# Expert-record storage retyped: packed weight records, their DRAM scratch and the slot tiles that read them back

A Trainium2 kernel in Tile, reviewed for correctness before it was run.

## The reference

~~~python
import numpy as np
import jax
import jax.numpy as jnp
def _softmax(x, axis=-1):
    return jax.nn.softmax(x, axis=axis)
def _gelu(x):
    return jax.nn.gelu(x, approximate=True)
def _silu(x):
    return jax.nn.silu(x)
def _sigmoid(x):
    return jax.nn.sigmoid(x)
def _layernorm(x, axis=-1, eps=1e-05):
    m = jnp.mean(x, axis=axis, keepdims=True)
    v = jnp.var(x, axis=axis, keepdims=True)
    return (x - m) / jnp.sqrt(v + eps)
def _scatter_add(tgt, idx, src, axis=0):
    return tgt.at[idx].add(src)
def _segment_sum(src, seg, n):
    return jax.ops.segment_sum(src, seg, n)
kernel_name = 'mk_recurrent_d1_jaxref_r8_0623eb'
def setup_inputs(seed: int=0):
    np.random.seed(seed)
    _w = jnp.asarray
    def _L0_attn_setup():
        import jax, jax.numpy as jnp
        import numpy as np
        B, S, H = (8, 128, 128)
        HEADS = 8
        HD = H // HEADS
        LAMBDA_INIT = 0.8
        LN_EPS = 1e-05
        key = jax.random.key(seed)
        ks = jax.random.split(key, 16)
        xavier = float(np.sqrt(6.0 / (H + H)))
        inp = {'hidden_states': jax.random.normal(ks[0], (B, S, H), dtype=jnp.float32), 'Wq': jax.random.uniform(ks[1], (H, H), jnp.float32, -xavier, xavier), 'bq': jnp.zeros((H,), jnp.float32), 'Wk': jax.random.uniform(ks[2], (H, H), jnp.float32, -xavier, xavier), 'bk': jnp.zeros((H,), jnp.float32), 'Wv': jax.random.uniform(ks[3], (H, H), jnp.float32, -xavier, xavier), 'bv': jnp.zeros((H,), jnp.float32), 'Wo': jax.random.uniform(ks[4], (H, H), jnp.float32, -xavier, xavier), 'bo': jnp.zeros((H,), jnp.float32), 'lambda_q1': 0.02 * jax.random.normal(ks[5], (HD,), jnp.float32), 'lambda_k1': 0.02 * jax.random.normal(ks[6], (HD,), jnp.float32), 'lambda_q2': 0.02 * jax.random.normal(ks[7], (HD,), jnp.float32), 'lambda_k2': 0.02 * jax.random.normal(ks[8], (HD,), jnp.float32), 'ln_w': jnp.ones((H,), jnp.float32), 'ln_b': jnp.zeros((H,), jnp.float32)}
        return inp
    _L0_attn_in = _L0_attn_setup()
    def _L0_ffn_setup():
        import jax, jax.numpy as jnp
        import numpy as np
        HIDDEN = 128
        NUM_EXPERTS = 8
        TOP_K = 2
        B, S = (2, 256)
        key = jax.random.key(seed)
        k1, k2, k3, k4, k5 = jax.random.split(key, 5)
        d, dff, E = (HIDDEN, 4 * HIDDEN, NUM_EXPERTS)
        x = jax.random.normal(k1, (B, S, d), dtype=jnp.float32)
        W1 = jax.random.normal(k2, (E, d, dff), dtype=jnp.float32) * (1.0 / np.sqrt(d))
        b1 = jax.random.normal(k3, (E, dff), dtype=jnp.float32) * 0.01
        W2 = jax.random.normal(k4, (E, dff, d), dtype=jnp.float32) * (1.0 / np.sqrt(dff))
        b2 = jax.random.normal(k5, (E, d), dtype=jnp.float32) * 0.01
        return {'x': x, 'W1': W1, 'b1': b1, 'W2': W2, 'b2': b2}
    _L0_ffn_in = _L0_ffn_setup()
    _d = {'L0_attn_hidden_states': _L0_attn_in['hidden_states'], 'L0_attn_Wq': _L0_attn_in['Wq'], 'L0_attn_bq': _L0_attn_in['bq'], 'L0_attn_Wk': _L0_attn_in['Wk'], 'L0_attn_bk': _L0_attn_in['bk'], 'L0_attn_Wv': _L0_attn_in['Wv'], 'L0_attn_bv': _L0_attn_in['bv'], 'L0_attn_Wo': _L0_attn_in['Wo'], 'L0_attn_bo': _L0_attn_in['bo'], 'L0_attn_lambda_q1': _L0_attn_in['lambda_q1'], 'L0_attn_lambda_k1': _L0_attn_in['lambda_k1'], 'L0_attn_lambda_q2': _L0_attn_in['lambda_q2'], 'L0_attn_lambda_k2': _L0_attn_in['lambda_k2'], 'L0_attn_ln_w': _L0_attn_in['ln_w'], 'L0_attn_ln_b': _L0_attn_in['ln_b'], 'L0_ffn_W1': _L0_ffn_in['W1'], 'L0_ffn_b1': _L0_ffn_in['b1'], 'L0_ffn_W2': _L0_ffn_in['W2'], 'L0_ffn_b2': _L0_ffn_in['b2']}
    _x0 = _d['L0_attn_hidden_states']
    _d['L0_attn_hidden_states'] = jax.random.normal(jax.random.fold_in(jax.random.key(seed), 1), (8, 512, 128), dtype=_x0.dtype)
    del _x0
    return _d
def reference(L0_attn_hidden_states, L0_attn_Wq, L0_attn_bq, L0_attn_Wk, L0_attn_bk, L0_attn_Wv, L0_attn_bv, L0_attn_Wo, L0_attn_bo, L0_attn_lambda_q1, L0_attn_lambda_k1, L0_attn_lambda_q2, L0_attn_lambda_k2, L0_attn_ln_w, L0_attn_ln_b, L0_ffn_W1, L0_ffn_b1, L0_ffn_W2, L0_ffn_b2):
    def _L0_attn_ref(hidden_states, Wq, bq, Wk, bk, Wv, bv, Wo, bo, lambda_q1, lambda_k1, lambda_q2, lambda_k2, ln_w, ln_b):
        import jax, jax.numpy as jnp
        import numpy as np
        B, S, H = (8, 128, 128)
        HEADS = 8
        HD = H // HEADS
        LAMBDA_INIT = 0.8
        LN_EPS = 1e-05
        b, s, h = hidden_states.shape
        q = hidden_states @ Wq + bq
        k = hidden_states @ Wk + bk
        v = hidden_states @ Wv + bv
        q = q.reshape(b, s, HEADS, HD).transpose(0, 2, 1, 3)
        k = k.reshape(b, s, HEADS, HD).transpose(0, 2, 1, 3)
        v = v.reshape(b, s, HEADS, HD).transpose(0, 2, 1, 3)
        scores = jnp.einsum('bhqd,bhkd->bhqk', q, k) / jnp.sqrt(jnp.float32(HD))
        attn = jax.nn.softmax(scores, axis=-1)
        half = HEADS // 2
        v1 = jnp.concatenate([v[:, :half], v[:, :half]], axis=1)
        v2 = jnp.concatenate([v[:, half:], v[:, half:]], axis=1)
        out1 = jnp.einsum('bhqk,bhkd->bhqd', attn, v1)
        out2 = jnp.einsum('bhqk,bhkd->bhqd', attn, v2)
        lam1 = jnp.exp(jnp.sum(lambda_q1 * lambda_k1))
        lam2 = jnp.exp(jnp.sum(lambda_q2 * lambda_k2))
        lam = lam1 - lam2 + LAMBDA_INIT
        attn_out = out1 - lam * out2
        attn_out = attn_out.transpose(0, 2, 1, 3).reshape(b, s, h)
        mu = jnp.mean(attn_out, axis=-1, keepdims=True)
        var = jnp.var(attn_out, axis=-1, keepdims=True)
        normed = (attn_out - mu) / jnp.sqrt(var + LN_EPS) * ln_w + ln_b
        attn_out = (1.0 - LAMBDA_INIT) * normed
        return attn_out @ Wo + bo
    def _L0_ffn_ref(x, W1, b1, W2, b2):
        import jax, jax.numpy as jnp
        import numpy as np
        HIDDEN = 128
        NUM_EXPERTS = 8
        TOP_K = 2
        B, S = (2, 256)
        Bm, Sm, d = x.shape
        E = W1.shape[0]
        x_flat = x.reshape(-1, d)
        h = jnp.mod(x_flat[:, :TOP_K].sum(axis=1).astype(jnp.int32), E)
        sel = jnp.stack([h, jnp.mod(h + 1, E)], axis=1)
        def step(acc, params):
            e, W1e, b1e, W2e, b2e = params
            w = jnp.any(sel == e, axis=1).astype(x.dtype) / TOP_K
            y = jnp.maximum(x_flat @ W1e + b1e, 0.0) @ W2e + b2e
            return (acc + w[:, None] * y, None)
        init = jnp.zeros_like(x_flat)
        out_flat, _ = jax.lax.scan(step, init, (jnp.arange(E), W1, b1, W2, b2))
        return out_flat.reshape(Bm, Sm, d)
    x = L0_attn_hidden_states
    xn = _layernorm(x, axis=-1)
    s = _L0_attn_ref(xn, L0_attn_Wq, L0_attn_bq, L0_attn_Wk, L0_attn_bk, L0_attn_Wv, L0_attn_bv, L0_attn_Wo, L0_attn_bo, L0_attn_lambda_q1, L0_attn_lambda_k1, L0_attn_lambda_q2, L0_attn_lambda_k2, L0_attn_ln_w, L0_attn_ln_b)
    g = _silu(_L0_ffn_ref(xn, L0_ffn_W1, L0_ffn_b1, L0_ffn_W2, L0_ffn_b2))
    x = x + s * g
    return x
_drawn_inputs = setup_inputs
def setup_inputs(seed=0):
    import zlib
    import numpy as np
    out = dict(_drawn_inputs(seed))
    spreads = {'L0_attn_bq': (0.0, 0.8),
     'L0_attn_bk': (0.0, 2.0),
     'L0_attn_bv': (0.0, 0.1),
     'L0_attn_bo': (0.0, 0.301),
     'L0_attn_ln_w': (1.0, 0.6),
     'L0_attn_ln_b': (0.0, 0.8)}
    factors = {'L0_attn_lambda_q1': 64.0,
     'L0_attn_lambda_k1': 45.911,
     'L0_attn_lambda_q2': 64.0,
     'L0_attn_lambda_k2': 64.0,
     'L0_ffn_b1': 42.798,
     'L0_ffn_b2': 31.351}
    for name, (base, spread) in spreads.items():
        noise = np.random.default_rng([zlib.crc32(name.encode()), seed]).standard_normal(out[name].shape)
        drawn = base * np.exp(spread * noise) if base else spread * noise
        out[name] = jnp.asarray(drawn.astype(out[name].dtype))
    for name, factor in factors.items():
        out[name] = (out[name] * factor).astype(out[name].dtype)
    return out
~~~

## The kernel before

This version produced NaN or inf:

~~~text
NonfiniteError: rec0_786 has 2046 nan elements, 0.7774501459143969%
~~~

~~~python
from collections import deque
from contextlib import ExitStack
import concourse.bass as bass
import concourse.tile as tile
from concourse import bass_utils, mybir
from concourse.masks import make_identity
from concourse._compat import with_exitstack
F32 = mybir.dt.float32
F16 = mybir.dt.float16
BF = mybir.dt.bfloat16
I32 = mybir.dt.int32
AF = mybir.ActivationFunctionType
ALU = mybir.AluOpType
AX = mybir.AxisListType
PSUM = bass.MemoryType.PSUM
P = 128
NB = 8
S = 512
D = 128
NH = 8
HD = 16
NJ = 4
NT = NB * NJ
E = 8
FF = 512
NFC = FF // P
EPS = 1e-5
LAMBDA_INIT = 0.8
NU = (NT * P + E * (P - 1)) // P
NUP = 40
XS = 256.0
WS = 256.0
HS = XS * WS
REC = 2 * FF + 2 * FF + 2 * NFC + 2 * D
@with_exitstack
def kernel_body(
    ctx: ExitStack,
    tc: tile.TileContext,
    x, Wq, bq, Wk, bk, Wv, bv, Wo, bo, lq1, lk1, lq2, lk2, ln_w, ln_b,
    W1, b1, W2, b2, out,
):
    nc = tc.nc
    scr_q = nc.dram_tensor("scr_q", [NB, 6, P, S], BF, kind="Internal").ap()
    scr_k = nc.dram_tensor("scr_k", [NB, 6, P, S], BF, kind="Internal").ap()
    scr_m = nc.dram_tensor("scr_m", [NB, 2, NH * NJ, P], BF, kind="Internal").ap()
    scr_x = nc.dram_tensor("scr_x", [NT * P, D], F32, kind="Internal").ap()
    scr_y = nc.dram_tensor("scr_y", [NU * P, D], F32, kind="Internal").ap()
    scr_e = nc.dram_tensor("scr_e", [E + 1, P, REC], F16, kind="Internal").ap()
    cst = ctx.enter_context(tc.tile_pool(name="cst", bufs=1))
    res = ctx.enter_context(tc.tile_pool(name="res", bufs=1))
    wk2 = ctx.enter_context(tc.tile_pool(name="wk2", bufs=2))
    wk3 = ctx.enter_context(tc.tile_pool(name="wk3", bufs=3))
    epool = ctx.enter_context(tc.tile_pool(name="epool", bufs=10))
    wpool = ctx.enter_context(tc.tile_pool(name="wpool", bufs=3))
    p_sc = ctx.enter_context(tc.tile_pool(name="p_sc", bufs=2, space=PSUM))
    p_mx = ctx.enter_context(tc.tile_pool(name="p_mx", bufs=2, space=PSUM))
    p_av = ctx.enter_context(tc.tile_pool(name="p_av", bufs=1, space=PSUM))
    p_h = ctx.enter_context(tc.tile_pool(name="p_h", bufs=1, space=PSUM))
    p_m = ctx.enter_context(tc.tile_pool(name="p_m", bufs=2, space=PSUM))
    def mtile(name, shape=None, dt=F32):
        return p_m.tile(shape or [P, 512], dt, tag="m", name=name)
    def const(name, shape, dt=F32):
        return cst.tile(shape, dt, tag=name, name=name)
    s_sb = res.tile([P, NT, D], F32, tag="s_sb", name="s_sb")
    xt = {}
    def load_x(b):
        xt[b] = wk3.tile([P, NJ, D], F32, tag="xin", name=f"xin{b}", bufs=4)
        nc.sync.dma_start(xt[b], x[b].rearrange("(p j) d -> p j d", j=NJ))
    load_x(0)
    wq_sb = const("wq_sb", [P, D])
    wk_sb = const("wk_sb", [P, D])
    wv_sb = const("wv_sb", [P, D])
    wo_sb = const("wo_sb", [P, D])
    nc.scalar.dma_start(wq_sb, Wq)
    nc.scalar.dma_start(wk_sb, Wk)
    qkb = const("qkb", [P, 2])
    nc.scalar.dma_start(qkb[:, 0:1], bq.rearrange("(p o) -> p o", o=1))
    nc.scalar.dma_start(qkb[:, 1:2], bk.rearrange("(p o) -> p o", o=1))
    lam_in = const("lam_in", [P, 4, HD])
    for i, l in enumerate((lq1, lk1, lq2, lk2)):
        nc.scalar.dma_start(lam_in[:, i, :], l.partition_broadcast(P))
    nc.scalar.dma_start(wv_sb, Wv)
    bv_bc = const("bv_bc", [P, D])
    nc.scalar.dma_start(bv_bc, bv.partition_broadcast(P))
    load_x(1)
    nc.sync.dma_start(wo_sb, Wo)
    lnwb = const("lnwb", [P, 2])
    nc.sync.dma_start(lnwb[:, 0:1], ln_w.rearrange("(p o) -> p o", o=1))
    nc.sync.dma_start(lnwb[:, 1:2], ln_b.rearrange("(p o) -> p o", o=1))
    bo_bc = const("bo_bc", [P, D])
    nc.sync.dma_start(bo_bc, bo.partition_broadcast(P))
    for b in range(2, 4):
        load_x(b)
    b1row = const("b1row", [E * NFC, P])
    nc.sync.dma_start(b1row, b1.rearrange("e (c p) -> (e c) p", p=P))
    ident = const("ident", [P, P])
    make_identity(nc, ident)
    ident16 = const("ident16", [P, P], BF)
    nc.vector.tensor_copy(ident16, ident)
    iota_i = const("iota_i", [P, P], I32)
    nc.gpsimd.iota(iota_i, pattern=[[1, P]], base=0, channel_multiplier=0)
    iota_f = const("iota_f", [P, P])
    nc.vector.tensor_copy(iota_f, iota_i)
    pid_i = const("pid_i", [P, 1], I32)
    nc.gpsimd.iota(pid_i, pattern=[[0, 1]], base=0, channel_multiplier=1)
    pid_f = const("pid_f", [P, 1])
    nc.vector.tensor_copy(pid_f, pid_i)
    upper = const("upper", [P, P], BF)
    nc.vector.tensor_scalar(upper, iota_f, pid_f, None, op0=ALU.is_gt)
    ones16 = const("ones16", [P, P], BF)
    nc.vector.memset(ones16, 1.0)
    mhalf = const("mhalf", [P, NT])
    nc.gpsimd.memset(mhalf, -0.5)
    wqp = const("wqp", [P, HD, NH])
    wkp = const("wkp", [P, HD, NH])
    nc.vector.tensor_scalar(
        wqp, wq_sb.rearrange("p (h d) -> p d h", d=HD), 0.25, None, op0=ALU.mult
    )
    nc.vector.tensor_copy(wkp, wk_sb.rearrange("p (h d) -> p d h", d=HD))
    wqp = wqp.rearrange("p d h -> p (d h)")
    wkp = wkp.rearrange("p d h -> p (d h)")
    identp = const("identp", [P, HD, NH])
    nc.vector.tensor_copy(identp, ident.rearrange("p (h d) -> p d h", d=HD))
    pb = mtile("ps_b")
    nc.tensor.matmul(
        pb[:, :2], lhsT=identp.rearrange("p d h -> p (d h)"), rhs=qkb, start=True, stop=True
    )
    qkbp = const("qkbp", [P, 2])
    nc.vector.tensor_scalar(qkbp[:, 0:1], pb[:, 0:1], 0.25, None, op0=ALU.mult)
    nc.vector.tensor_copy(qkbp[:, 1:2], pb[:, 1:2])
    lprod = const("lprod", [P, 2, HD])
    for i in range(2):
        nc.vector.tensor_mul(lprod[:, i, :], lam_in[:, 2 * i, :], lam_in[:, 2 * i + 1, :])
    lsum = const("lsum", [P, 2])
    nc.vector.tensor_reduce(lsum, lprod, AX.X, ALU.add)
    lexp = const("lexp", [P, 2])
    nc.scalar.activation(lexp, lsum, AF.Exp)
    nlam = const("nlam", [P, 1])
    nc.vector.tensor_sub(nlam, lexp[:, 1:2], lexp[:, 0:1])
    nc.vector.tensor_scalar(nlam, nlam, LAMBDA_INIT, None, op0=ALU.subtract)
    wvm = const("wvm", [P, D // 2])
    nc.vector.scalar_tensor_tensor(
        wvm, wv_sb[:, D // 2:], nlam, wv_sb[:, :D // 2], op0=ALU.mult, op1=ALU.add
    )
    bvm = const("bvm", [P, D // 2])
    nc.vector.scalar_tensor_tensor(
        bvm, bv_bc[:, D // 2:], nlam, bv_bc[:, :D // 2], op0=ALU.mult, op1=ALU.add
    )
    NST = 2
    qst = [const(f"qst{i}", [P, NH, S], BF) for i in range(NST)]
    kst = [const(f"kst{i}", [P, NH, S], BF) for i in range(NST)]
    vag = [const(f"vag{i}", [P, NJ, 4, 32]) for i in range(2)]
    for t in kst:
        nc.gpsimd.memset(t[96:98], 1.0)
    for t in vag:
        nc.gpsimd.memset(t[:, :, :, 17:32], 0.0)
        nc.gpsimd.memset(t[:, :, :, 16:17], 1.0)
    def rstd_of(mv, n, tag):
        ve = wk3.tile([P, n], F32, tag="ve" + tag, name="ve" + tag)
        nc.vector.tensor_scalar(ve, mv[:, :, 1], EPS, None, op0=ALU.add)
        r = wk3.tile([P, n], F32, tag="rs" + tag, name="rs" + tag)
        nc.gpsimd.tensor_tensor(r, ve, mhalf[:, :n], op=ALU.pow)
        return r
    def norm_tiles(src, dst, tag, first):
        st = wk3.tile([P, NJ, 6], F32, tag="st" + tag, name="st" + tag)
        mv = wk3.tile([P, NJ, 2], F32, tag="mv" + tag, name="mv" + tag)
        for j in range(NJ):
            nc.vector.bn_stats(st[:, j, :], src[:, j, :])
        for j in range(NJ):
            nc.vector.bn_aggr(mv[:, j, :], st[:, j, :])
        r = rstd_of(mv, NJ, tag)
        nm = wk3.tile([P, NJ], F32, tag="nm" + tag, name="nm" + tag)
        nc.vector.tensor_scalar(nm, mv[:, :, 0], -1.0, None, op0=ALU.mult)
        for j in range(NJ):
            eng = nc.vector if first else nc.gpsimd
            eng.tensor_scalar(
                dst[:, j, :], src[:, j, :], nm[:, j:j + 1], r[:, j:j + 1],
                op0=ALU.add, op1=ALU.mult,
            )
    s01 = const("s01", [P, NT])
    def layer_norm(b):
        if b + 3 < NB and b > 0:
            load_x(b + 3)
        xs = xt.pop(b)
        xn = wk3.tile([P, NJ, D], F32, tag="xn", name=f"xn{b}")
        norm_tiles(xs, xn, "x", b == 0)
        nc.vector.tensor_tensor(
            s01[:, b * NJ:(b + 1) * NJ], xn[:, :, 0], xn[:, :, 1], op=ALU.add
        )
        nc.sync.dma_start(
            scr_x[b * NJ * P:(b + 1) * NJ * P].rearrange("(j p) d -> p j d", p=P),
            xn,
        )
        return xn
    def prep(b, xn=None):
        if xn is None:
            xn = wk3.tile([P, NJ, D], F32, tag="xn", name=f"xp{b}")
            nc.sync.dma_start(
                xn, scr_x[b * NJ * P:(b + 1) * NJ * P].rearrange("(j p) d -> p j d", p=P)
            )
            yield
        tr = mtile(f"ps_t{b}")
        for j in range(NJ):
            nc.tensor.transpose(tr[:, j * P:(j + 1) * P], xn[:, j, :], ident)
        xT = wk2.tile([P, S], F32, tag="xT", name=f"xT{b}")
        nc.scalar.copy(xT, tr)
        yield
        for w, bi, dst, scr in ((wqp, 0, qst, scr_q), (wkp, 1, kst, scr_k)):
            ps = mtile(f"ps_qk{b}_{bi}")
            nc.tensor.matmul(ps, lhsT=w, rhs=xT, start=True, stop=True)
            pl = wk2.tile([P, 3, S], BF, tag="pl", name=f"pl{b}_{bi}")
            r1 = wk2.tile([P, S], F32, tag="r1", name=f"r1{b}_{bi}")
            nc.scalar.activation(pl[:, 0, :], ps, AF.Identity, bias=qkbp[:, bi:bi + 1])
            nc.vector.scalar_tensor_tensor(
                r1, ps, qkbp[:, bi:bi + 1], pl[:, 0, :], op0=ALU.add, op1=ALU.subtract
            )
            nc.gpsimd.tensor_scalar(
                pl[:, 1, :], r1, 1.0, 0.0, op0=ALU.mult, op1=ALU.add
            )
            nc.gpsimd.tensor_tensor(pl[:, 2, :], r1, pl[:, 1, :], op=ALU.subtract)
            yield
            pick = (0, 0, 0, 1, 1, 2) if bi == 0 else (0, 1, 2, 0, 1, 0)
            sv = scr[b].rearrange("t p s -> p t s")
            if bi == 0:
                nc.sync.dma_start(sv[:, 0:3, :], pl[:, 0:1, :].to_broadcast([P, 3, S]))
                nc.sync.dma_start(sv[:, 3:5, :], pl[:, 1:2, :].to_broadcast([P, 2, S]))
                nc.sync.dma_start(sv[:, 5:6, :], pl[:, 2:3, :])
            else:
                nc.sync.dma_start(sv[:, 0:3, :], pl)
                nc.sync.dma_start(sv[:, 3:5, :], pl[:, 0:2, :])
                nc.sync.dma_start(sv[:, 5:6, :], pl[:, 0:1, :])
            nc.sync.dma_start(
                dst[b % NST][0:96].rearrange("p h s -> p (h s)"),
                scr[b].rearrange("t (d h) s -> (t d) (h s)", h=NH),
            )
            yield
        pv = mtile(f"ps_v{b}")
        for j in range(NJ):
            nc.tensor.matmul(
                pv[:, j * 64:(j + 1) * 64], lhsT=xT[:, j * P:(j + 1) * P], rhs=wvm,
                start=True, stop=True,
            )
        for j in range(NJ):
            nc.vector.tensor_tensor(
                vag[b % 2][:, j, :, 0:HD],
                pv[:, j * 64:(j + 1) * 64].rearrange("p (h d) -> p h d", d=HD),
                bvm.rearrange("p (h d) -> p h d", d=HD), op=ALU.add,
            )
        yield
    def rowmax(b):
        qs, ks = qst[b % NST], kst[b % NST]
        mx = wk2.tile([P, NH * NJ], F32, tag="mx", name=f"mx{b}")
        for h in range(NH):
            for j in range(NJ):
                ps = p_mx.tile([P, S], F32, tag="mx", name=f"ps_mx{b}_{h}_{j}")
                nc.tensor.matmul(
                    ps, lhsT=qs[0:96, h, j * P:(j + 1) * P], rhs=ks[0:96, h, :],
                    start=True, stop=True,
                )
                nc.vector.tensor_reduce(mx[:, h * NJ + j:h * NJ + j + 1], ps, AX.X, ALU.max)
                yield
        nm = wk2.tile([P, 2, NH * NJ], BF, tag="nmx", name=f"nmx{b}")
        nc.vector.tensor_scalar(nm[:, 0, :], mx, -1.0, None, op0=ALU.mult)
        nc.vector.scalar_tensor_tensor(
            nm[:, 1, :], mx, -1.0, nm[:, 0, :], op0=ALU.mult, op1=ALU.subtract
        )
        tp = mtile(f"ps_nm{b}", [P, P], BF)
        nc.tensor.transpose(tp[0:64, :], nm.rearrange("p r c -> p (r c)"), ident16)
        nt = wk2.tile([64, P], BF, tag="nt", name=f"nt{b}")
        nc.vector.tensor_copy(nt, tp[0:64, :])
        nc.sync.dma_start(scr_m[b].rearrange("r c p -> (r c) p"), nt)
        nc.sync.dma_start(
            qs[96:98].rearrange("p h s -> p (h s)"), scr_m[b].rearrange("r c p -> r (c p)")
        )
        yield
    aS = {}
    def attention(b):
        qs, ks, va = qst[b % NST], kst[b % NST], vag[b % 2]
        for g in range(2):
            av = p_av.tile([P, S], F32, tag="av", name=f"ps_av{b}_{g}")
            for c in range(NJ):
                es = []
                for jh in range(4):
                    h = 4 * g + jh
                    ps = p_sc.tile([P, S], F32, tag="sc", name=f"ps_sc{b}_{h}_{c}")
                    nc.tensor.matmul(
                        ps, lhsT=ks[0:98, h, c * P:(c + 1) * P], rhs=qs[0:98, h, :],
                        start=True, stop=True,
                    )
                    e = epool.tile([P, S], F32, tag="e", name=f"e{b}_{h}_{c}")
                    nc.scalar.activation(e, ps, AF.Exp)
                    es.append(e)
                    yield
                for jh in range(4):
                    nc.tensor.matmul(
                        av[32 * jh:32 * jh + 32, :], lhsT=va[:, c, jh, :], rhs=es[jh],
                        start=(c == 0), stop=(c == NJ - 1), tile_position=(0, 32 * jh),
                    )
            avs = wk2.tile([P, S], F32, tag="avs", name=f"avs{b}_{g}")
            nc.scalar.copy(avs, av)
            fill.append(attn_out(b, g, avs))
    def attn_out(b, g, avs):
        tr = mtile(f"ps_a{b}_{g}")
        for j in range(NJ):
            nc.tensor.transpose(tr[:, j * P:(j + 1) * P], avs[:, j * P:(j + 1) * P], ident)
        tv = tr.rearrange("p (j h c) -> p j h c", j=NJ, c=32)
        rd = wk2.tile([P, NJ, 4], F32, tag="rd", name=f"rd{b}_{g}")
        nc.vector.reciprocal(rd, tv[:, :, :, HD])
        if g == 0:
            aS[b] = wk2.tile([P, NJ, D], F32, tag="aS", name=f"aS{b}")
        a = aS[b]
        nc.vector.tensor_tensor(
            a[:, :, g * 64:(g + 1) * 64].rearrange("p j (h d) -> p j h d", d=HD),
            tv[:, :, :, 0:HD], rd.unsqueeze(3).to_broadcast([P, NJ, 4, HD]), op=ALU.mult,
        )
        yield
        if g == 0:
            return
        an = wk2.tile([P, NJ, D], F32, tag="an", name=f"an{b}")
        norm_tiles(a, an, "a", False)
        yield
        tr = mtile(f"ps_at{b}")
        for j in range(NJ):
            nc.tensor.transpose(tr[:, j * P:(j + 1) * P], an[:, j, :], ident)
        aT = wk2.tile([P, S], F32, tag="aT", name=f"aT{b}")
        nc.scalar.copy(aT, tr)
        yield
        po = mtile(f"ps_o{b}")
        for j in range(NJ):
            nc.tensor.matmul(
                po[:, j * P:(j + 1) * P], lhsT=aT[:, j * P:(j + 1) * P], rhs=wop,
                start=True, stop=True,
            )
        nc.vector.tensor_tensor(
            s_sb[:, b * NJ:(b + 1) * NJ, :], po.rearrange("p (j d) -> p j d", d=D),
            bop.unsqueeze(1).to_broadcast([P, NJ, D]), op=ALU.add,
        )
        yield
    osc = 0.5 * (1.0 - LAMBDA_INIT)
    wop = const("wop", [P, D])
    bop = const("bop", [P, D])
    def out_proj_setup():
        nc.vector.tensor_scalar(
            wop, wo_sb, lnwb[:, 0:1], osc, op0=ALU.mult, op1=ALU.mult
        )
        lb = const("lb", [P, P])
        nc.vector.tensor_scalar(
            lb, lnwb[:, 1:2].to_broadcast([P, P]), osc, None, op0=ALU.mult
        )
        ps = mtile("ps_bo")
        nc.tensor.matmul(ps[:, :D], lhsT=lb, rhs=wo_sb, start=True, stop=True)
        nc.vector.scalar_tensor_tensor(
            bop, bo_bc, 0.5, ps[:, :D], op0=ALU.mult, op1=ALU.add
        )
    nb1 = const("nb1", [P, E, NFC])
    def expert_setup():
        ps = mtile("ps_b1")
        nc.tensor.transpose(ps[:, :E * NFC], b1row, ident[:E * NFC, :E * NFC])
        nc.vector.tensor_scalar(
            nb1.rearrange("p e c -> p (e c)"), ps[:, :E * NFC], -HS, None, op0=ALU.mult
        )
        cc = {}
        yield
        def put_sum(g, other):
            nc.vector.tensor_tensor(cc[g], cc[g], cc[other], op=ALU.add)
            nc.sync.dma_start(scr_e[g, :, 4 * FF + 2 * NFC:], cc[g].bitcast(F16))
        for e in range(E):
            w1 = wk2.tile([P, FF], F32, tag="w1in", name=f"w1in{e}")
            w2 = wk2.tile([P, NFC, D], F32, tag="w2in", name=f"w2in{e}")
            nc.sync.dma_start(w1, W1[e])
            b2e = wk2.tile([P, D], F32, tag="b2e", name=f"b2e{e}")
            nc.sync.dma_start(b2e, b2[e].partition_broadcast(P))
            nc.sync.dma_start(w2, W2[e].rearrange("(c p) d -> p c d", p=P))
            rec = wk2.tile([P, REC], F16, tag="rec", name=f"rec{e}")
            hi, lo = rec[:, 0:FF], rec[:, FF:2 * FF]
            w2s = rec[:, 2 * FF:4 * FF].bitcast(F32)
            nbs = rec[:, 4 * FF:4 * FF + 2 * NFC].bitcast(F32)
            nc.scalar.activation(hi, w1, AF.Copy, scale=WS)
            nc.vector.scalar_tensor_tensor(
                lo, w1, WS, hi, op0=ALU.mult, op1=ALU.subtract
            )
            nc.gpsimd.tensor_scalar(
                w2s, w2.rearrange("p c d -> p (c d)"), 0.5 / HS, 0.0,
                op0=ALU.mult, op1=ALU.add,
            )
            nc.vector.tensor_copy(nbs, nb1[:, e, :])
            ps = mtile(f"ps_c{e}")
            for c in range(NFC):
                nb = wk2.tile([P, P], F32, tag="nb", name=f"nb{e}_{c}")
                nc.vector.tensor_copy(nb, nb1[:, e, c:c + 1].to_broadcast([P, P]))
                nc.tensor.matmul(
                    ps[:, :D], lhsT=nb, rhs=w2s[:, c * D:(c + 1) * D],
                    start=(c == 0), stop=(c == NFC - 1),
                )
            cc[e] = wk3.tile([P, D], F32, tag="cc", name=f"cc{e}")
            if e == 0:
                c0 = const("c0", [P, D])
            nc.vector.scalar_tensor_tensor(
                cc[e], b2e, 0.5, ps[:, :D], op0=ALU.mult, op1=ALU.subtract
            )
            n = 4 * FF + 2 * NFC
            nc.sync.dma_start(scr_e[e, :, :n], rec[:, :n])
            if e == 0:
                nc.sync.dma_start(scr_e[E, :, :n], rec[:, :n])
                nc.vector.tensor_copy(c0, cc[0])
                cc[E] = c0
                nc.sync.dma_start(scr_e[E, :, n:], c0.bitcast(F16))
            else:
                put_sum(e - 1, e)
            yield
        put_sum(E - 1, E)
        yield
    inv_i = const("inv_i", [P, NUP], I32)
    pos_i = const("pos_i", [P, NT], I32)
    grp_i = const("grp_i", [P, NUP], I32)
    def floor_nonneg(src, n, tag):
        ti = const("fi" + tag, [P, n], I32)
        nc.vector.tensor_copy(ti, src)
        tf = const("ff" + tag, [P, n])
        nc.vector.tensor_copy(tf, ti)
        gt = const("fg" + tag, [P, n])
        nc.vector.tensor_tensor(gt, tf, src, op=ALU.is_gt)
        nc.vector.tensor_sub(tf, tf, gt)
        return tf
    def routing():
        sg = const("sg", [P, NT])
        nc.vector.tensor_scalar(sg, s01, 0.0, None, op0=ALU.is_ge)
        nc.vector.tensor_scalar(sg, sg, 2.0, -1.0, op0=ALU.mult, op1=ALU.add)
        ab = const("ab", [P, NT])
        nc.vector.tensor_mul(ab, s01, sg)
        fl = floor_nonneg(ab, NT, "s")
        nc.vector.tensor_mul(fl, fl, sg)
        nc.vector.tensor_scalar(fl, fl, 32.0, None, op0=ALU.add)
        h8 = const("h8", [P, NT])
        nc.vector.tensor_scalar(h8, fl, 0.125, None, op0=ALU.mult)
        f8 = floor_nonneg(h8, NT, "h")
        hm = const("hm", [P, NT])
        nc.vector.scalar_tensor_tensor(hm, f8, -8.0, fl, op0=ALU.mult, op1=ALU.add)
        oh = const("oh", [P, E, NT])
        oh16 = const("oh16", [P, E, NT], BF)
        for g in range(E):
            nc.vector.tensor_scalar(oh[:, g, :], hm, float(g), None, op0=ALU.is_equal)
        nc.vector.tensor_copy(oh16, oh)
        yield
        rank = mtile("ps_rank")
        tot = mtile("ps_tot")
        ohf = oh16.rearrange("p g t -> p (g t)")
        nc.tensor.matmul(rank[:, :E * NT], lhsT=upper, rhs=ohf, start=True, stop=True)
        nc.tensor.matmul(tot[:, :E * NT], lhsT=ones16, rhs=ohf, start=True, stop=True)
        tots = const("tots", [P, E, NT])
        nc.vector.tensor_copy(tots.rearrange("p g t -> p (g t)"), tot[:, :E * NT])
        keep = const("keep", [P, E, NT])
        nc.vector.memset(keep, 1.0)
        nc.vector.memset(keep[:, :, 0:1], 0.0)
        cum = const("cum", [P, E, NT])
        nc.vector.tensor_tensor_scan(
            cum.rearrange("p g t -> p (g t)"), keep.rearrange("p g t -> p (g t)"),
            tots.rearrange("p g t -> p (g t)"), 0.0, op0=ALU.mult, op1=ALU.add,
        )
        tl = const("tl", [P, E])
        nc.vector.tensor_scalar(
            tl, cum[:, :, NT - 1], float(P - 1), 1.0 / P, op0=ALU.add, op1=ALU.mult
        )
        nt = floor_nonneg(tl, E, "t")
        end = const("end", [P, E])
        nc.vector.tensor_tensor_scan(
            end, keep[:, 0, 1:2].to_broadcast([P, E]), nt, 0.0, op0=ALU.mult, op1=ALU.add
        )
        beg = const("beg", [P, E])
        nc.vector.tensor_sub(beg, end, nt)
        nc.vector.tensor_scalar(beg, beg, float(P), None, op0=ALU.mult)
        at = const("at", [P, E, NT])
        nc.vector.tensor_sub(at, cum, tots)
        nc.vector.tensor_tensor(
            at, at, rank[:, :E * NT].rearrange("p (g t) -> p g t", t=NT), op=ALU.add
        )
        nc.vector.tensor_tensor(
            at, at, beg.unsqueeze(2).to_broadcast([P, E, NT]), op=ALU.add
        )
        nc.vector.tensor_mul(at, at, oh)
        pos = const("pos", [P, NT])
        nc.vector.tensor_reduce(pos, at.rearrange("p g t -> p t g"), AX.X, ALU.add)
        nc.vector.tensor_copy(pos_i, pos)
        pu = const("pu", [P, NT])
        nc.vector.tensor_scalar(pu, pos, 1.0 / P, None, op0=ALU.mult)
        pu = floor_nonneg(pu, NT, "u")
        pr = const("pr", [P, NT])
        nc.vector.scalar_tensor_tensor(
            pr, pu, -float(P), pos, op0=ALU.mult, op1=ALU.add
        )
        ge = const("ge", [P, NUP, E])
        nc.vector.tensor_tensor(
            ge, iota_f[:, :NUP].unsqueeze(2).to_broadcast([P, NUP, E]),
            end.unsqueeze(1).to_broadcast([P, NUP, E]), op=ALU.is_ge,
        )
        gs = const("gs", [P, NUP])
        nc.vector.tensor_reduce(gs, ge, AX.X, ALU.add)
        nc.vector.tensor_scalar(gs, gs, float(E - 1), None, op0=ALU.min)
        nc.vector.tensor_copy(grp_i, gs)
        yield
        ps = mtile("ps_inv")
        for t in range(NT):
            A = wk3.tile([P, P], BF, tag="A", name=f"A{t}")
            nc.vector.tensor_scalar(A, iota_f, pr[:, t:t + 1], None, op0=ALU.is_equal)
            B = wk3.tile([P, 2, NUP], BF, tag="B", name=f"B{t}")
            nc.vector.tensor_scalar(
                B[:, 0, :], iota_f[:, :NUP], pu[:, t:t + 1], float(t),
                op0=ALU.is_equal, op1=ALU.mult,
            )
            nc.vector.tensor_scalar(
                B[:, 1, :], iota_f[:, :NUP], pu[:, t:t + 1], pid_f,
                op0=ALU.is_equal, op1=ALU.mult,
            )
            nc.tensor.matmul(
                ps[:, :2 * NUP], lhsT=A, rhs=B.rearrange("p r u -> p (r u)"),
                start=(t == 0), stop=(t == NT - 1),
            )
            if t % 8 == 7:
                yield
        iv = const("iv", [P, 2, NUP])
        nc.vector.tensor_copy(iv.rearrange("p r u -> p (r u)"), ps[:, :2 * NUP])
        ivf = const("ivf", [P, NUP])
        nc.vector.scalar_tensor_tensor(
            ivf, iv[:, 0, :], float(P), iv[:, 1, :], op0=ALU.mult, op1=ALU.add
        )
        nc.vector.tensor_copy(inv_i, ivf)
        yield
    slots = {}
    def slot_load(u):
        xg = wk3.tile([P, D], F32, tag="xg", name=f"xg{u}", bufs=4)
        nc.gpsimd.indirect_dma_start(
            out=xg, out_offset=None, in_=scr_x,
            in_offset=bass.IndirectOffsetOnAxis(ap=inv_i[:, u:u + 1], axis=0),
        )
        w = wpool.tile([P, 2, REC], F16, tag="w", name=f"w{u}")
        r = nc.sync.value_load(grp_i[0:1, u:u + 1], min_val=0, max_val=E - 1)
        nc.sync.dma_start(
            w, scr_e[bass.ds(r, 2)].rearrange("e p f -> p e f")
        )
        slots[u] = (xg, w)
    def slot(u):
        if u == 0:
            slot_load(0)
            slot_load(1)
        if u + 2 < NU:
            slot_load(u + 2)
        xg, w = slots.pop(u)
        tr = mtile(f"ps_x{u}")
        nc.tensor.transpose(tr[:, :P], xg, ident)
        xh = wk2.tile([P, 2, P], F16, tag="xh", name=f"xh{u}")
        nc.scalar.activation(xh[:, 0, :], tr[:, :P], AF.Copy, scale=XS)
        nc.vector.scalar_tensor_tensor(
            xh[:, 1, :], tr[:, :P], XS, xh[:, 0, :], op0=ALU.mult, op1=ALU.subtract
        )
        yield
        hid = []
        for e in range(2):
            ph = p_h.tile([P, FF], F32, tag="h", name=f"ps_h{u}_{e}")
            for c in range(NFC):
                for n, (wi, xi) in enumerate(((0, 0), (0, 1), (1, 0))):
                    nc.tensor.matmul(
                        ph[:, c * P:(c + 1) * P],
                        lhsT=w[:, e, wi * FF + c * P:wi * FF + (c + 1) * P],
                        rhs=xh[:, xi, :], start=(n == 0), stop=(n == 2),
                    )
                if c == 1:
                    yield
            hd = wk2.tile([P, NFC, P], F32, tag="hd", name=f"hd{u}_{e}", bufs=3)
            nbs = w[:, e, 4 * FF:4 * FF + 2 * NFC].bitcast(F32)
            nc.vector.tensor_tensor(
                hd, ph.rearrange("p (c t) -> p c t", t=P),
                nbs.unsqueeze(2).to_broadcast([P, NFC, P]), op=ALU.max,
            )
            hid.append(hd)
            yield
        py = mtile(f"ps_y{u}")
        for e in range(2):
            w2s = w[:, e, 2 * FF:4 * FF].bitcast(F32)
            for c in range(NFC):
                nc.tensor.matmul(
                    py[:, :D], lhsT=hid[e][:, c, :], rhs=w2s[:, c * D:(c + 1) * D],
                    start=(e == 0 and c == 0), stop=(e == 1 and c == NFC - 1),
                )
                if c == 1:
                    yield
            if e == 0:
                yield
        ys = wk3.tile([P, D], F32, tag="ys", name=f"ys{u}")
        nc.vector.tensor_tensor(
            ys, py[:, :D], w[:, 0, 4 * FF + 2 * NFC:].bitcast(F32), op=ALU.add
        )
        nc.sync.dma_start(scr_y[u * P:(u + 1) * P], ys)
        yield
    def finish(b):
        f = wk2.tile([P, NJ, D], F32, tag="f", name=f"f{b}")
        for j in range(NJ):
            t = b * NJ + j
            nc.gpsimd.indirect_dma_start(
                out=f[:, j, :], out_offset=None, in_=scr_y,
                in_offset=bass.IndirectOffsetOnAxis(ap=pos_i[:, t:t + 1], axis=0),
            )
        xs = wk3.tile([P, NJ, D], F32, tag="xin", name=f"xo{b}", bufs=4)
        nc.sync.dma_start(xs, x[b].rearrange("(p j) d -> p j d", j=NJ))
        th = wk2.tile([P, NJ, D], F32, tag="th", name=f"th{b}")
        nc.scalar.activation(th, f, AF.Tanh, scale=0.5)
        nc.vector.scalar_tensor_tensor(th, th, 1.0, f, op0=ALU.add, op1=ALU.mult)
        yield
        nc.gpsimd.tensor_tensor(th, th, s_sb[:, b * NJ:(b + 1) * NJ, :], op=ALU.mult)
        nc.vector.tensor_tensor(xs, th, xs, op=ALU.add)
        nc.sync.dma_start(out[b].rearrange("(p j) d -> p j d", j=NJ), xs)
        yield
    fill = deque()
    back = deque()
    def take(q):
        while q:
            try:
                next(q[0])
                return True
            except StopIteration:
                q.popleft()
        return False
    def drain(gen):
        for _ in gen:
            pass
    drain(prep(0, layer_norm(0)))
    drain(prep(1, layer_norm(1)))
    for b in range(2, NB):
        layer_norm(b)
    out_proj_setup()
    back.append(routing())
    back.append(expert_setup())
    for u in range(NU):
        back.append(slot(u))
    mxg = rowmax(0)
    for _ in mxg:
        take(back)
    n_back = 4 + 1 + 1 + 4 + E + 1 + NU * 9
    total = NB * 32
    done = 0
    for b in range(NB):
        mxg = rowmax(b + 1) if b + 1 < NB else iter(())
        if b + 2 < NB:
            nxt = prep(b + 2)
        else:
            nxt = iter(())
        step = 0
        for _ in attention(b):
            next(mxg, None)
            take(fill)
            step += 1
            want = (b * 32 + step) * n_back // (total - 24)
            while done < want and take(back):
                done += 1
        drain(mxg)
        drain(nxt)
    while take(back):
        pass
    while take(fill):
        pass
    fin = [finish(b) for b in range(NB)]
    for f in fin:
        drain(f)
_INS = ['L0_attn_hidden_states', 'L0_attn_Wq', 'L0_attn_bq', 'L0_attn_Wk', 'L0_attn_bk',
        'L0_attn_Wv', 'L0_attn_bv', 'L0_attn_Wo', 'L0_attn_bo', 'L0_attn_lambda_q1',
        'L0_attn_lambda_k1', 'L0_attn_lambda_q2', 'L0_attn_lambda_k2', 'L0_attn_ln_w',
        'L0_attn_ln_b', 'L0_ffn_W1', 'L0_ffn_b1', 'L0_ffn_W2', 'L0_ffn_b2']
_OUTS = [((8, 512, 128), 'float32')]
def kernel(**inputs):
    import numpy as _np
    import concourse.bacc as _bacc
    import concourse.tile as _tile
    from concourse import mybir as _mybir
    from concourse.bass_utils import run_bass_kernel_spmd as _run
    nc = _bacc.Bacc("TRN2", target_bir_lowering=False, num_devices=1)
    arrays, args = {}, []
    for name in _INS:
        a = _np.ascontiguousarray(inputs[name])
        if a.dtype.kind in "iu":
            a = a.astype(_np.int64)
        arrays[f"in_{name}_dram"] = a
        args.append(nc.dram_tensor(f"in_{name}_dram", a.shape, _mybir.dt.from_np(a.dtype), kind="ExternalInput").ap())
    for i, (shape, dtype) in enumerate(_OUTS):
        dt = _mybir.dt.from_np(_np.dtype(dtype))
        args.append(nc.dram_tensor(f"out_{i}_dram", shape, dt, kind="ExternalOutput").ap())
    with _tile.TileContext(nc) as tc:
        kernel_body(tc, *args)
    r = _run(nc, [arrays], core_ids=[0])
    got = tuple(r.results[0][f"out_{i}_dram"] for i in range(len(_OUTS)))
    return got[0]
~~~

## The change

Each expert's packed record holds W1 as fp16 high and low halves, then fp32 scaled W2, the fp32 negated bias and the fp32 output constant. The record tile, its DRAM scratch and the per-slot tile are now declared fp32, so the fp32 fields are stored and moved in their own type. Only the W1 section is viewed as fp16, through a bitcast for the split writes and for the matmul weights. Named offsets RW2, RB1 and RCC replace the hand-written half-word arithmetic.

~~~diff
--- before.py
+++ after.py
@@ -30,9 +30,12 @@
 NUP = 40
 XS = 256.0
 WS = 256.0
 HS = XS * WS
-REC = 2 * FF + 2 * FF + 2 * NFC + 2 * D
+RW2 = FF
+RB1 = RW2 + FF
+RCC = RB1 + NFC
+REC = RCC + D
 @with_exitstack
 def kernel_body(
     ctx: ExitStack,
     tc: tile.TileContext,
@@ -44,9 +47,9 @@
     scr_k = nc.dram_tensor("scr_k", [NB, 6, P, S], BF, kind="Internal").ap()
     scr_m = nc.dram_tensor("scr_m", [NB, 2, NH * NJ, P], BF, kind="Internal").ap()
     scr_x = nc.dram_tensor("scr_x", [NT * P, D], F32, kind="Internal").ap()
     scr_y = nc.dram_tensor("scr_y", [NU * P, D], F32, kind="Internal").ap()
-    scr_e = nc.dram_tensor("scr_e", [E + 1, P, REC], F16, kind="Internal").ap()
+    scr_e = nc.dram_tensor("scr_e", [E + 1, P, REC], F32, kind="Internal").ap()
     cst = ctx.enter_context(tc.tile_pool(name="cst", bufs=1))
     res = ctx.enter_context(tc.tile_pool(name="res", bufs=1))
     wk2 = ctx.enter_context(tc.tile_pool(name="wk2", bufs=2))
     wk3 = ctx.enter_context(tc.tile_pool(name="wk3", bufs=3))
@@ -362,20 +365,21 @@
         cc = {}
         yield
         def put_sum(g, other):
             nc.vector.tensor_tensor(cc[g], cc[g], cc[other], op=ALU.add)
-            nc.sync.dma_start(scr_e[g, :, 4 * FF + 2 * NFC:], cc[g].bitcast(F16))
+            nc.sync.dma_start(scr_e[g, :, RCC:], cc[g])
         for e in range(E):
             w1 = wk2.tile([P, FF], F32, tag="w1in", name=f"w1in{e}")
             w2 = wk2.tile([P, NFC, D], F32, tag="w2in", name=f"w2in{e}")
             nc.sync.dma_start(w1, W1[e])
             b2e = wk2.tile([P, D], F32, tag="b2e", name=f"b2e{e}")
             nc.sync.dma_start(b2e, b2[e].partition_broadcast(P))
             nc.sync.dma_start(w2, W2[e].rearrange("(c p) d -> p c d", p=P))
-            rec = wk2.tile([P, REC], F16, tag="rec", name=f"rec{e}")
-            hi, lo = rec[:, 0:FF], rec[:, FF:2 * FF]
-            w2s = rec[:, 2 * FF:4 * FF].bitcast(F32)
-            nbs = rec[:, 4 * FF:4 * FF + 2 * NFC].bitcast(F32)
+            rec = wk2.tile([P, RCC], F32, tag="rec", name=f"rec{e}")
+            hl = rec[:, :RW2].bitcast(F16)
+            hi, lo = hl[:, 0:FF], hl[:, FF:2 * FF]
+            w2s = rec[:, RW2:RB1]
+            nbs = rec[:, RB1:RCC]
             nc.scalar.activation(hi, w1, AF.Copy, scale=WS)
             nc.vector.scalar_tensor_tensor(
                 lo, w1, WS, hi, op0=ALU.mult, op1=ALU.subtract
             )
@@ -397,15 +401,14 @@
                 c0 = const("c0", [P, D])
             nc.vector.scalar_tensor_tensor(
                 cc[e], b2e, 0.5, ps[:, :D], op0=ALU.mult, op1=ALU.subtract
             )
-            n = 4 * FF + 2 * NFC
-            nc.sync.dma_start(scr_e[e, :, :n], rec[:, :n])
+            nc.sync.dma_start(scr_e[e, :, :RCC], rec)
             if e == 0:
-                nc.sync.dma_start(scr_e[E, :, :n], rec[:, :n])
+                nc.sync.dma_start(scr_e[E, :, :RCC], rec)
                 nc.vector.tensor_copy(c0, cc[0])
                 cc[E] = c0
-                nc.sync.dma_start(scr_e[E, :, n:], c0.bitcast(F16))
+                nc.sync.dma_start(scr_e[E, :, RCC:], c0)
             else:
                 put_sum(e - 1, e)
             yield
         put_sum(E - 1, E)
@@ -531,9 +534,9 @@
         nc.gpsimd.indirect_dma_start(
             out=xg, out_offset=None, in_=scr_x,
             in_offset=bass.IndirectOffsetOnAxis(ap=inv_i[:, u:u + 1], axis=0),
         )
-        w = wpool.tile([P, 2, REC], F16, tag="w", name=f"w{u}")
+        w = wpool.tile([P, 2, REC], F32, tag="w", name=f"w{u}")
         r = nc.sync.value_load(grp_i[0:1, u:u + 1], min_val=0, max_val=E - 1)
         nc.sync.dma_start(
             w, scr_e[bass.ds(r, 2)].rearrange("e p f -> p e f")
         )
@@ -553,30 +556,31 @@
             xh[:, 1, :], tr[:, :P], XS, xh[:, 0, :], op0=ALU.mult, op1=ALU.subtract
         )
         yield
         hid = []
+        w1 = w[:, :, :RW2].bitcast(F16)
         for e in range(2):
             ph = p_h.tile([P, FF], F32, tag="h", name=f"ps_h{u}_{e}")
             for c in range(NFC):
                 for n, (wi, xi) in enumerate(((0, 0), (0, 1), (1, 0))):
                     nc.tensor.matmul(
                         ph[:, c * P:(c + 1) * P],
-                        lhsT=w[:, e, wi * FF + c * P:wi * FF + (c + 1) * P],
+                        lhsT=w1[:, e, wi * FF + c * P:wi * FF + (c + 1) * P],
                         rhs=xh[:, xi, :], start=(n == 0), stop=(n == 2),
                     )
                 if c == 1:
                     yield
             hd = wk2.tile([P, NFC, P], F32, tag="hd", name=f"hd{u}_{e}", bufs=3)
-            nbs = w[:, e, 4 * FF:4 * FF + 2 * NFC].bitcast(F32)
+            nbs = w[:, e, RB1:RCC]
             nc.vector.tensor_tensor(
                 hd, ph.rearrange("p (c t) -> p c t", t=P),
                 nbs.unsqueeze(2).to_broadcast([P, NFC, P]), op=ALU.max,
             )
             hid.append(hd)
             yield
         py = mtile(f"ps_y{u}")
         for e in range(2):
-            w2s = w[:, e, 2 * FF:4 * FF].bitcast(F32)
+            w2s = w[:, e, RW2:RB1]
             for c in range(NFC):
                 nc.tensor.matmul(
                     py[:, :D], lhsT=hid[e][:, c, :], rhs=w2s[:, c * D:(c + 1) * D],
                     start=(e == 0 and c == 0), stop=(e == 1 and c == NFC - 1),
@@ -586,9 +590,9 @@
             if e == 0:
                 yield
         ys = wk3.tile([P, D], F32, tag="ys", name=f"ys{u}")
         nc.vector.tensor_tensor(
-            ys, py[:, :D], w[:, 0, 4 * FF + 2 * NFC:].bitcast(F32), op=ALU.add
+            ys, py[:, :D], w[:, 0, RCC:], op=ALU.add
         )
         nc.sync.dma_start(scr_y[u * P:(u + 1) * P], ys)
         yield
     def finish(b):
~~~

## The check

The check is the build for the chip, then a run in the instruction-level simulator with its race detector on. The run must end, and the outputs must be finite and agree with the reference within bounds. The ways it can end:

A. it passes
B. a data race: two accesses to the same memory (SBUF, PSUM or DRAM) that nothing orders, a PSUM bank conflict among them
C. a semaphore race: a wait that different increments can meet, or an increment or clear that is not ordered with a wait and can change what the wait sees
D. deadlock or hang: instructions wait on each other for ever, whether the build finds the cycle, the simulator stops, or the run times out
E. NaN or inf turns up in an output or on the way
F. wrong values: finite, but they differ from the reference by more than the check allows
G. a read of memory that was never written or still holds another tile's data, or an access out of bounds
H. the build refuses the kernel: no space, an operand or instruction that the hardware rules do not allow, or a check of the builder such as low-precision accumulation
I. the chip stops the program with an error

## The review, before the run

**What stopped the earlier version.** The message reports 2046 NaNs at 0.7774 %, which is 263168 elements, or 128 × 2056. That is `rec[:, :n]` read as fp16. The low halves of the fp32 fields (512 of W2 and 4 of bias) act as random 16-bit patterns, and 1/32 of those have an all-ones exponent. 516/2056/32 = 0.78 % matches, so the data was sound and only the view was wrong.

**Can the new view be non-finite?** The W1 section is now fp16 pairs read as fp32. The fp32 exponent field is the odd half's five exponent bits plus its top three mantissa bits. All ones there requires that half to be inf or NaN already. `hi` is W1·256, about 22 typical and near 110 at the extreme, and `lo` is smaller. Closed.

**Layout.** RW2=512, RB1=1024, RCC=1028 and REC=1156 words. The byte offsets 0, 2048, 4096 and 4112 equal the old half-word offsets 0, 1024, 2048 and 2056. `hl` has 1024 halves: `hi` is 0:512 and `lo` is 512:1024. In the slot, `wi * FF + c * P` ends at 1024, inside `w1`. All fp32 fields start on 4-byte boundaries.

**Initialisation.** `rec` is [P, RCC], and `hi`, `lo`, `w2s` and `nbs` cover all 1028 words before `nc.sync.dma_start(scr_e[e, :, :RCC], rec)`. The constant column of records 0–6 comes from `put_sum(e - 1, e)`, of record 7 from `put_sum(E - 1, E)`, and of record 8 from `c0`. `bass.ds(r, 2)` with r ≤ 7 ends at record 8 of 9.

**Space and slots.** `w` stays at 9248 B × 3 and `rec` shrinks from 4624 to 4112 B. `w` is loaded two ahead, so three are live for `bufs=3`; `xg` has three live of 4. PSUM is 2+2+1+1+2 = 8 banks. `ps_inv` or `py` can hold one `m` slot across yields, but the tiles passing through the other never depend on it. `rank` and `tot` hold both with nothing between. The tile structure is unchanged from a version that built.

**Ordering.** There are no manual semaphores. Scratch writes precede their reads in program order, and Tile derives the waits. The dynamic read of `scr_e` needs the tracker to cover the possible records; that dependency is unchanged. `qst`, `kst` and `vag` alternate by parity, with `prep(b+2)` emitted after `attention(b)`.

**Accumulation.** The `av` groups write separate 32-partition quadrants with `start=(c == 0)`. As the Trainium skill's PSUM page states, clearing written bits works per bank and quadrant, so they do not disturb each other. The `ph` column groups run one after another, each finished before the next starts.

**Numerics.** `max(HS·h, -HS·b1)` times W2·0.5/HS, plus 0.5·b2 + 0.5·b1@W2, gives half of relu(h+b1)@W2+b2. Summing two experts gives the reference mix. The final step `(tanh(f/2)+1)·f` times half of s is s·silu(f). The three fp16 products keep about 22 bits. Six bf16 plane products in 96 rows, plus two row-max rows, cover the scores. Exp inputs stay near or below zero.

**Routing.** At most 5112//128 = 39 units are needed and all 39 are written. Empty slots gather token 0, which is harmless. Truncation toward zero and floor-mod are handled through the sign and the +32. The reconstructed indices use bf16-exact values.

**Least trusted place.** `w1 = w[:, :, :RW2].bitcast(F16)` narrows a three-dimensional, non-contiguous slice. The earlier code showed widening on 2-D slices and narrowing on whole tiles. It should scale the outer steps by two, the record step to 2·REC, and double the unit-step last dimension. After that, the slot and finish phases, together with attention, may not have run before the earlier stop.

A 0.77, B 0.05, C 0.01, D 0.03, E 0.04, F 0.05, G 0.02, H 0.03, I 0.00

Forecast: A.

## The result

The version passed the check.

## Why

**What the earlier run decides.** It stopped with "rec0_786 has 2046 nan elements, 0.7774501459143969%". That fraction implies 263168 elements, which is 128 × 2056, the size of the old `rec[:, :n]` seen as fp16. In each row 516 of those halves are the low halves of fp32 words: 512 of W2 and 4 of bias. About one in 32 such bit patterns has an all-ones fp16 exponent, so about 2064 are expected and 2046 were found. The bytes were good fp32 numbers; the declared type was wrong.

**Why the new types are clean.** `scr_e`, `rec` and `w` are now F32, so the W2, bias and constant fields are read in their own type. The one reinterpreted section is the other way round: fp16 pairs seen as fp32. The fp32 exponent is the upper half's five exponent bits plus three mantissa bits. It is all ones only if that half is already inf or NaN, and W1 × 256 stays far below the fp16 maximum.

With the DMAs written without a bitcast, all three declarations had to change together. With `scr_e` or `w` left F16, the same low halves would have been under a half-precision view again, or a sync-queue DMA would have had two dtypes.

**Layout.** RW2, RB1, RCC and REC are 512, 1024, 1028 and 1156 words, so the four fields start at the old byte offsets 0, 2048, 4096 and 4112. `w1 = w[:, :, :RW2].bitcast(F16)` must turn a row step of 1156 words into 2312 halves and keep 1024 halves per record. Then `wi * FF + c * P` picks the high or low block inside it. A step left at 1156 would have fed the second expert from the middle of the first record, where the low halves of W2 include NaN patterns as fp16. The pass shows that the view is right.

**Coverage.** `rec` ends at RCC, and `hi`, `lo`, `w2s` and `nbs` fill it. The constant column is stored separately by `put_sum` for records 0 to 7 and from `c0` for record 8. Omitting record 8's weights or constant would have left unwritten DRAM inside `bass.ds(r, 2)` when r is 7.

**Order through DRAM.** `back` holds `routing()`, then `expert_setup()`, then the slots, and `take` exhausts its head first. Every store to `scr_e` is therefore emitted before the first slot load, and Tile turns that order into waits. The race detector found nothing unordered, the read at a runtime record index included.

**Slots.** `slot(u)` loads `u + 2` after `slot(u-1)` has been fully emitted, so three `w` tiles fit `bufs=3`. Loading three ahead would emit the load of a fourth `w` tile before this slot's readers were emitted.

**Numbers.** `max(HS·h, -HS·b1)` times W2·0.5/HS, plus `cc`, is half of relu(h+b1)@W2+b2, and the adjacent constants are summed. The comparison agrees with this.

**Not settled.** The margin to the bounds is not printed. No run isolates the fp16 split or the bf16 planes, and other inputs are not run. The message does not name the instruction at which the finite check fired; among the accesses to `rec`, only the DMA reads of `rec[:, :n]` have the size it implies.

## On a chip

Nothing shown is a run on a chip. The Trainium skill's "ScalarE: Activation LUTs" page gives a measured error of up to 165 ULP for hardware exp on inputs in [1,2), and nothing shown says whether the simulator reproduces the tables, so the numeric margin on a chip remains open.

## The review in hindsight

The forecast was right. The deciding step was reading the NaN fraction back into a tile: "128 × 2056. That is `rec[:, :n]` read as fp16", then predicting 0.78 % from the low halves. That showed a fault of view and not of data. The second step was checking the opposite view bit by bit: an all-ones fp32 exponent "requires that half to be inf or NaN already".

Two points rested on less than a proof. For the runtime-indexed read of `scr_e` the review says "that dependency is unchanged". The earlier run stopped on expert 0's record, so it gave no evidence about that read's ordering; the stronger argument was the review's sentence before it, "Scratch writes precede their reads in program order", which the order of `back` bears out.

The bitcast of the sliced three-dimensional tile was rightly named least trusted, but "It should scale the outer steps" was an expectation about the builder, with no line shown that proved it. Only the run settled that.

## What to carry to other kernels

When a record packs several float types, check each tile, DRAM buffer and DMA view under the type it is declared with: the low half of a sound fp32 word can be a NaN as fp16. Finite fp16 pairs seen as fp32 cannot be NaN or inf, so declaring a mix of fp16 and fp32 as fp32 does not by itself raise this false alarm when the record is moved. In a retyping change, convert every offset to bytes on both sides, confirm that producer, scratch and consumer all changed together, and check the outer step of any bitcast slice. A NaN count and percentage in a tool message may factor into a tile size and a bit-pattern rate, as here, which helps to tell a wrong view from wrong data.
